# A change to a kernel

A Trainium2 kernel in raw Bass. Each change is traced through the code before it is run; then its result is given, and at the end why.

## The inputs

From the reference program:

~~~python
kernel_name = 'mk_adaln_d1_jaxref_r8_82b141'
~~~

The reference program's inputs, by name, type and shape:

~~~text
L0_attn_hidden_states: float32 [1, 1024, 512]
L0_attn_q_weight: float32 [512, 512]
L0_attn_q_scale: float32 [512]
L0_attn_k_weight: float32 [128, 512]
L0_attn_k_scale: float32 [128]
L0_attn_v_weight: float32 [128, 512]
L0_attn_v_scale: float32 [128]
L0_attn_o_weight: float32 [512, 512]
L0_attn_o_scale: float32 [512]
L0_ffn_gate_w: float32 [16, 512]
L0_ffn_w_gate_up: float32 [16, 256, 512]
L0_ffn_w_down: float32 [16, 512, 128]
L0_ffn_shared_w_gate_up: float32 [1024, 512]
L0_ffn_shared_w_down: float32 [512, 512]
L0_c: float32 [1, 512]
L0_wmod: float32 [512, 3072]
~~~

## The kernel

This version passes the check below. Parts that the changes do not touch are left out, as marked.

~~~python
import concourse.bass as bass
from concourse import mybir
from contextlib import ExitStack
P = 128
S = 1024
D = 512
KC = D // P
TT = S // P
HALF = 512
NH, NKV, DH = 32, 8, 16
G = NH // NKV
# ... lines 12 to 25 stand in the diff
    ALU, ACT, AX = mybir.AluOpType, mybir.ActivationFunctionType, mybir.AxisListType.X
    x_t = x.rearrange("(t p) n -> p t n", p=P)
    out_t = out.rearrange("(t p) n -> p t n", p=P)
    wmod_k = wmod.rearrange("(k p) n -> p k n", p=P)
    ctx = ExitStack()
    with ctx:
        def sb(name, shape, dt=f32):
# ... lines 33 to 39 stand in the diff
        r1 = sb("r1", [P, 12288])
        r2 = sb("r2", [P, TT * D])
        r3 = sb("r3", [P, TT * D])
        rx = sb("rx", [P, TT * D])
        sgu_sb = sb("sgu_sb", [P, KC, 2 * SI])
        r5 = sb("r5", [P, KC * D])
        tmp = sb("tmp", [P, 3, D])
# ... lines 47 to 71 stand in the diff
        sd_sb = r5[:].rearrange("p (k n) -> p k n", k=KC)
        asT = r2[:].rearrange("p (k n) -> p k n", k=KC)
# ... lines 74 to 80 left out
        scol = sb("scol", [P, QK_TILES])
        qk_sc = sb("qk_sc", [P, QK_TILES])
# ... lines 83 to 85 left out
        mcol = sb("mcol", [P, 2, KC])
        stats = sb("stats", [P, TT, 6])
# ... lines 88 to 98 stand in the diff
        both = c_flat[:, 256:400].rearrange("p (t e) -> p t e", e=E)
        cand = rt[:, 0:128].rearrange("p (t e) -> p t e", e=E)
        hot = rt[:, 128:416].rearrange("p (k t e) -> p k t e", k=TOPK, e=E)
        col = sb("col", [P, 6, TT])
        wcol = sb("wcol", [P, TOPK, TT])
        rev = sb("rev", [P, E])
        pos_f = sb("pos_f", [P, TOPK, TT])
# ... lines 106 to 132 stand in the diff
        h2_ready, h2_t, h2T_ready, logits = sem("h2_ready"), sem("h2_t"), sem("h2T_ready"), sem("logits")
        shift_ready, exp_ready, hot_ready, ranks = sem("shift_ready"), sem("exp_ready"), sem("hot_ready"), sem("ranks")
        pos_ready, rows_out, tile_ready = sem("pos_ready"), sem("rows_out"), sem("tile_ready")
        s_gu, s_silu, s_act, s_down, s_added = (sem(n) for n in ("s_gu", "s_silu", "s_act", "s_down", "s_added"))
        xs_in = [sem("xs_in0"), sem("xs_in1")]
        x_tr, xT_ready, gu_mm, sg_ready = sem("x_tr"), sem("xT_ready"), sem("gu_mm"), sem("sg_ready")
        act_ready, act_tr, actT_ready = sem("act_ready"), sem("act_tr"), sem("actT_ready")
        dn_mm, y_ready = sem("dn_mm"), sem("y_ready")
        y_out = [sem("y_out0"), sem("y_out1")]
        got_y = [sem("got_y0"), sem("got_y1")]
# ... lines 143 to 207 stand in the diff
                group(i * 2 + 2, 0)
# ... lines 209 to 220 stand in the diff
            sp.wait_ge(rows_out, 16 * TOPK * TT)
            def load_rows(j, b):
                sp.dma_start(xs[:, b, :], rows_d[bass.ds(j * P, P), :]).then_inc(xs_in[b], 16)
# ... lines 224 to 237 left out
        def _(pool):
# ... lines 239 to 242 left out
            pool.wait_ge(consts, 3)
            nc.gpsimd.affine_select(out=ident[:], in_=ident[:], compare_op=ALU.not_equal, fill=1.0, base=0,
                                    pattern=[[-1, P]], channel_multiplier=1).then_inc(consts, 1)
            nc.gpsimd.affine_select(out=before[:], in_=before[:], compare_op=ALU.is_gt, fill=0.0, base=0,
# ... lines 247 to 278 stand in the diff
                for k in range(TOPK):
                    nc.gpsimd.indirect_dma_start(
# ... lines 281 to 294 left out
        def _(act):
# ... lines 296 to 300 left out
            for h in range(2):
# ... lines 302 to 304 left out
                if h == 0:
                    act.wait_ge(w_in, 16)
                    nc.scalar.activation(absw, signw, ACT.Abs).then_inc(abs_ready, 1)
                    act.wait_ge(abs_ready, 1)
                    nc.scalar.activation(signw, signw, ACT.Sign).then_inc(sign_ready, 1)
            act.wait_ge(wo_in, 16)
# ... lines 311 to 323 stand in the diff
                    for i in range(2):
                        act.wait_ge(scores, g * 32 + (2 * s + i + 1))
# ... lines 326 to 387 left out
        def _(dve):
            linked = [0]
            def link(ins):
                linked[0] += 1
                ins.then_inc(dve_chain, 1)
# ... lines 393 to 410 stand in the diff
                dve.wait_ge(std_ready, h + 1)
                link(V.reciprocal(rstd[:, 4 * h:4 * h + 4], rstd[:, 4 * h:4 * h + 4]))
                for t in range(4 * h, 4 * h + 4):
                    V.tensor_scalar(xn[:, t, :], x_sb[:, t, :], mv[:, t, 0:1], rstd[:, t:t + 1],
                                    ALU.subtract, ALU.mult).then_inc(xn_ready, 1)
# ... lines 416 to 424 stand in the diff
            for n in range(2 * KC):
                half, k = divmod(n, KC)
# ... lines 427 to 456 stand in the diff
                dve.wait_ge(v_ready, half + 1)
            dve.wait_ge(w_sums, 2)
            link(V.tensor_scalar(za, ps[:, 4, :], 1.0 / D, 1e-8, ALU.mult, ALU.max))
            link(V.tensor_tensor(rows[:, 4, :], za, rows[:, 4, :], ALU.mult))
            for j in range(4):
                dve.wait_ge(mod_mm, j + 3)
                src = ps[:, 5 + j % 2, :]
                if j in (0, 3):
# ... lines 465 to 467 left out
                    ins = V.scalar_tensor_tensor(out=rows[:, j, :], in0=z, scalar=1.0, in1=za,
                                                 op0=ALU.subtract, op1=ALU.mult)
                else:
# ... lines 471 to 517 stand in the diff
                V.engine_nop().then_inc(o_mm_read, 1)
                nan_to_num(z, za, zm)
# ... lines 520 to 566 left out
            link(V.tensor_tensor(lg, ps[:, 5, 0:TT * E].rearrange("p (t e) -> p t e", e=E),
                                 cnt[:, 2, :].unsqueeze(1).to_broadcast([P, TT, E]), ALU.add))
            for k in range(TOPK):
# ... lines 570 to 576 stand in the diff
            V.tensor_copy(tile_ei[:], tile_e[:, 1, :]).then_inc(tile_ready, 1)
            for n in range(2 * KC):
# ... lines 579 to 621 left out
        def _(pe):
            T = nc.tensor
            def mm(o, lhsT, rhs, k, n):
                return T.matmul(o, lhsT, rhs, start=(k == 0), stop=(k == n - 1))
# ... lines 626 to 633 stand in the diff
            pe.wait_ge(c_ready, 2)
            for j in range(2):
                pe.wait_ge(wmod_in[j], 16)
                for n in range(KC):
                    for k in range(KC):
                        last = mm(ps[:, 3, KC * j + n:KC * j + n + 1], wmod_ring[:, j, k, n * P:(n + 1) * P],
# ... lines 640 to 642 left out
            for k in range(KC):
                last = mm(ps[:, 4, :], ones[:], absw_o[:, k, :], k, KC)
            last.then_inc(w_sums, 1)
            for n in range(2 * KC):
                half, k = divmod(n, KC)
# ... lines 648 to 676 stand in the diff
                    pe.wait_ge(mod_read, j - 3)
                for k in range(KC):
# ... lines 679 to 708 stand in the diff
                half, kt = divmod(s, TT)
                pe.wait_ge(probs_ready, g * 32 + (2 * s + 2))
                if s == 0:
                    pe.wait_ge(vg_ready, g + 1)
                if kt == 0 and not (first and half == 0):
                    pe.wait_ge(o_read, g * 2 + half)
                for hd in range(G):
                    last = T.matmul(ps[32 * hd:32 * hd + 32, 4, :], vg[:, par, kt, :],
                                    probs[:, (2 * s + hd // 2) % 4, (hd % 2) * HALF:(hd % 2 + 1) * HALF],
# ... lines 718 to 746 stand in the diff
                group(i * 2 + 2, 0)
# ... lines 748 to 755 stand in the diff
                    last = mm(ps[:, t % 2, :], oT[:, m, t * P:(t + 1) * P], signw_o[:, m, :], m, KC)
                last.then_inc(o_mm, 1)
            pe.wait_ge(gate_in, 16)
            for half in range(2):
                pe.wait_ge(h2_ready, 4 * half + 4)
                for k in range(KC):
# ... lines 762 to 764 left out
                    for t in range(4):
                        last = T.transpose(ps[:, 2 + n % 2, t * P:(t + 1) * P],
# ... lines 767 to 864 left out
def kernel(**inputs):
# ... lines 866 to 868 left out
    a = {k.removeprefix("L0_"): np.asarray(v) for k, v in inputs.items()}
    def chunks(w_t):
# ... lines 871 to 881 stand in the diff
        "wgu": a["ffn_w_gate_up"].reshape(E, 2 * I, KC, P).transpose(3, 0, 2, 1).reshape(P, E, KC * 2 * I),
# ... lines 883 to 895 left out
~~~

## The check

Each version is built for the chip and then run in the instruction-level simulator with its race detector on. The run must end, and the outputs must be finite and agree with the reference within bounds. A version can fail by a data race, a semaphore race, a deadlock, NaN or inf, wrong values, a read of memory that it has not written, or a refusal by the build. The simulator fills memory that was never written with NaN and refuses most reads of bytes that still belong to an earlier tile. The race detector takes semaphore waits and drains, with what follows from them, as order. Queue order serves between TensorE's matmuls and transposes, except in the row-tile case below; on another engine it does not order a compute instruction's write after an earlier compute instruction's read, whatever the distance. It also counts as data races, when nothing orders them, two engines on one PSUM bank and 32-partition quadrant, reads included; two matmuls from different row tiles of one tiling mode into one bank and quadrant; and two Pool instructions in which different Q7 cores both read or both write the same 16 partitions, the cores being counted from each operand's start partition. A wait on an engine's compute instruction covers its earlier compute instructions. Most reads of SBUF or PSUM bytes last written under another tensor's name are refused, padding included.

## Change 1, to the kernel above

~~~diff
--- before.py
+++ after.py
@@ -12,14 +12,20 @@
 KV = NKV * DH
 QK_TILES = (D + KV) // P
 PARTS = 3
-PAIRS = ((0, 0), (0, 1), (1, 0), (0, 2), (2, 0), (1, 1))
-KROWS = len(PAIRS) * DH
+Q_PARTS_OF = (3, 2, 1)
+KROWS = sum(Q_PARTS_OF) * DH
 AROWS = KROWS + PARTS
 E, I, TOPK = 16, 128, 2
 SI = 512
 TILES = (TOPK * S - E) // P + E
+PARTS_OUT = 32 * QK_TILES
 LN_EPS = 1e-5
 MAX_BANKS = 3
+HALF_UNITS = G * (TT // 2) * 2
+PERIOD = ([("unit", n) for n in (0, 1)] + [("transpose", 1)] + [("unit", n) for n in range(2, HALF_UNITS + 2)]
+          + [("transpose", 0)] + [("unit", n) for n in range(HALF_UNITS + 2, 2 * HALF_UNITS)])
+LEAD = 46
+assert len(PERIOD) % MAX_BANKS == 0
 BIG = 1e6
 def build(nc, x, wqkv, wo, qk_scale, v_scale, o_scale, gate, wgu, wd, sgu, sd, c, wmod, out):
     f32, bf16, i32 = mybir.dt.float32, mybir.dt.bfloat16, mybir.dt.int32
@@ -33,7 +39,10 @@
             return ctx.enter_context(nc.sbuf_tensor(name, shape, dt))
         def sem(name):
             return ctx.enter_context(nc.semaphore(name))
-        q_parts_d = nc.dram_tensor("q_parts_d", [PARTS, D + KV, S], bf16).ap()
+        q_parts_d = nc.dram_tensor("q_parts_d", [NKV, PARTS, DH, G, S], bf16).ap()
+        k_parts_d = nc.dram_tensor("k_parts_d", [PARTS, KV, S], bf16).ap()
+        o_d = nc.dram_tensor("o_d", [NKV, 2, G, 2 * DH, HALF], f32).ap()
+        inv_d = nc.dram_tensor("inv_d", [NKV, 2, G, HALF], f32).ap()
         rows_d = nc.dram_tensor("rows_d", [TILES * P, D], f32).ap()
         moe_d = nc.dram_tensor("moe_d", [TILES * P, D], f32).ap()
         wgu_sb = sb("wgu_sb", [P, E, KC * 2 * I])
@@ -47,25 +56,27 @@
         rows = sb("rows", [P, 5, D])
         c_bc = sb("c_bc", [P, KC, P])
         ident = sb("ident", [P, P])
+        identb = sb("identb", [P, P], bf16)
         before = sb("before", [P, P])
         ones = sb("ones", [P, P])
         x_sb = rx[:].rearrange("p (t n) -> p t n", n=D)
         wmod_ring = r1[:, 0:4096].rearrange("p (b k n) -> p b k n", b=2, k=KC)
-        absw = r1[:, 4096:7168].rearrange("p (k n) -> p k n", k=KC)
-        absw_o = r1[:, 7168:9216].rearrange("p (k n) -> p k n", k=KC)
-        signw = r1[:, 9216:12288].rearrange("p (k n) -> p k n", k=KC)
-        parts_st = r1[:, 4096:5632].bitcast(bf16).rearrange("p (b a n) -> p b a n", b=2, a=PARTS)
+        signw = r1[:, 4096:7168].rearrange("p (k n) -> p k n", k=KC)
+        absw = r1[:, 7168:10240].rearrange("p (k n) -> p k n", k=KC)
+        absw_o = r1[:, 10240:12288].rearrange("p (k n) -> p k n", k=KC)
+        v_sb = r1[:, 10240:12288].rearrange("p (t h n) -> p t h n", t=TT, h=NKV)
+        zq = r1[:, 8704:9728].rearrange("p (b n) -> p b n", b=2)
+        parts_st = r1[:, 7168:8704].bitcast(bf16).rearrange("p (b a n) -> p b a n", b=2, a=PARTS)
         signw_o = r5[:].rearrange("p (k n) -> p k n", k=KC)
         xn = r2[:].rearrange("p (t n) -> p t n", n=D)
         hT = r3[:].rearrange("p (k n) -> p k n", k=KC)
-        q_ring = r1[:, 0:4096].bitcast(bf16).rearrange("p (b h n) -> p b h n", b=2, h=G)
-        k_ring = r1[:, 4096:5120].bitcast(bf16).rearrange("p (b n) -> p b n", b=2)
-        ov = r1[:, 5120:6144].rearrange("p (b n) -> p b n", b=2)
-        vg = r1[:, 6144:6656].rearrange("p (b t n) -> p b t n", b=2, t=TT)
-        v_sb = r1[:, 6656:8704].rearrange("p (t h n) -> p t h n", t=TT, h=NKV)
+        q_ring = r1[:, 0:4096].bitcast(bf16).rearrange("p (b f h n) -> p b f h n", b=2, f=2, h=G)
+        k_all = r1[:, 4096:8192].bitcast(bf16).rearrange("p (h n) -> p h n", h=NKV)
+        ov = r1[:, 8192:9216].rearrange("p (b n) -> p b n", b=2)
+        vg = r1[:, 9216:9728].rearrange("p (b t n) -> p b t n", b=2, t=TT)
         probs = rx[:].rearrange("p (b n) -> p b n", b=4)
         oT = r2[:].rearrange("p (m n) -> p m n", m=KC)
-        den = r3[:].rearrange("p (m n) -> p m n", m=KC)
+        inv = r3[:].rearrange("p (m n) -> p m n", m=KC)
         wd_sb = r1[:, 0:8192].rearrange("p (e n) -> p e n", e=E)
         h2T = r1[:, 8192:12288].rearrange("p (k n) -> p k n", k=KC)
         h2 = r3[:].rearrange("p (t n) -> p t n", n=D)
@@ -88,11 +99,13 @@
         mv = sb("mv", [P, TT, 2])
         rstd = sb("rstd", [P, TT])
         gate_sb = sb("gate_sb", [P, KC, E])
-        mxh = sb("mxh", [P, 2 * G * TT])
-        mxc = sb("mxc", [P, G * TT])
+        mxh = sb("mxh", [P, 2, HALF_UNITS])
         rt = sb("rt", [P, 448])
-        mneg = rt[0:G * TT, 0:2 * P].rearrange("p (a n) -> p a n", n=P)
-        mparts = rt[0:G * TT, 2 * P:2 * P + 192].bitcast(bf16).rearrange("p (a n) -> p a n", n=P)
+        mxc = rt[:, 0:16]
+        mrest = rt[:, 16:48].rearrange("p (a n) -> p a n", a=2)
+        mcols = rt[:, 48:72].bitcast(bf16).rearrange("p (a n) -> p a n", a=PARTS)
+        mparts = rt[0:PARTS * 16, 72:200].bitcast(bf16).rearrange("p (b n) -> p b n", b=2)
+        sums = rt[:, 200:232].rearrange("p (b n) -> p b n", b=2)
         c_flat = c_bc[:].rearrange("p k n -> p (k n)")
         lg = c_flat[:, 0:128].rearrange("p (t e) -> p t e", e=E)
         pr = c_flat[:, 128:256].rearrange("p (t e) -> p t e", e=E)
@@ -106,27 +119,33 @@
         pos = sb("pos", [P, TOPK, TT], i32)
         cnt_i = c_flat[:, 400:432].bitcast(i32).rearrange("p (a e) -> p a e", e=E)
         cnt = sb("cnt", [P, 4, E])
-        tile_no = sb("tile_no", [1, TILES])
+        tile_no = rt[0:1, 416:416 + TILES]
         tile_cmp = tmp[0:1, 2, 0:TILES * E].rearrange("p (j e) -> p j e", e=E)
-        tile_e = mxh[0:1, 0:2 * TILES].rearrange("p (a n) -> p a n", a=2)
+        tile_e = mxh[0:1, :, 0:TILES]
         tile_ei = sb("tile_ei", [1, TILES], i32)
         ps = ctx.enter_context(nc.psum_tensor("ps", [P, 8, HALF], f32))
-        x_in, w_in, wo_in, small_in, c_in = (sem(n) for n in ("x_in", "w_in", "wo_in", "small_in", "c_in"))
+        w_in, wo_in, small_in, c_in = (sem(n) for n in ("w_in", "wo_in", "small_in", "c_in"))
+        x_in = [sem(f"x_in{n}") for n in range(TT // 2)]
         wmod_in = [sem("wmod_in0"), sem("wmod_in1")]
         consts, abs_ready, sign_ready, c_ready = (sem(n) for n in ("consts", "abs_ready", "sign_ready", "c_ready"))
-        w_sums, mod_mm, mod_read = sem("w_sums"), sem("mod_mm"), sem("mod_read")
+        scales_ready, w_sums, mod_mm, mod_read = sem("scales_ready"), sem("w_sums"), sem("mod_mm"), sem("mod_read")
         var_ready, std_ready, xn_ready = sem("var_ready"), sem("std_ready"), sem("xn_ready")
         h_t, hT_ready, qkv_mm, qkv_read = sem("h_t"), sem("hT_ready"), sem("qkv_mm"), sem("qkv_read")
         parts_ready, v_ready, v_ones = sem("parts_ready"), sem("v_ready"), sem("v_ones")
         parts_out = [sem("parts_out0"), sem("parts_out1")]
-        qk_in = [sem("qk_in0"), sem("qk_in1")]
+        k_in = sem("k_in")
+        q_in = [[sem(f"q_in{b}{h}") for h in range(2)] for b in range(2)]
         max_row_in = [sem("max_row_in0"), sem("max_row_in1")]
-        k_ones = sem("k_ones")
-        max_scores, max_read, max_cols = sem("max_scores"), sem("max_read"), sem("max_cols")
-        max_t, max_parts = sem("max_t"), sem("max_parts")
+        k_ones, identb_ready = sem("k_ones"), sem("identb_ready")
+        max_slot, max_read = sem("max_slot"), sem("max_read")
+        max_cols, max_parts = sem("max_cols"), sem("max_parts")
         scores, probs_ready, pv_done = sem("scores"), sem("probs_ready"), sem("pv_done")
         o_read, vg_ready = sem("o_read"), sem("vg_ready")
         o_out = [sem("o_out0"), sem("o_out1")]
+        o_in = [sem("o_in0"), sem("o_in1")]
+        sums_in = [sem("sums_in0"), sem("sums_in1")]
+        inv_out = [sem("inv_out0"), sem("inv_out1")]
+        inv_ready = sem("inv_ready")
         wgu_in, sgu_in, wd_in, sd_in = sem("wgu_in"), sem("sgu_in"), sem("wd_in"), sem("sd_in")
         gate_in, x2_in, zero_ready, zero_out = sem("gate_in"), sem("x2_in"), sem("zero_ready"), sem("zero_out")
         oT_ready, o_mm, o_mm_read = sem("oT_ready"), sem("o_mm"), sem("o_mm_read")
@@ -143,65 +162,106 @@
         out_ready, out_done = sem("out_ready"), sem("out_done")
         dve_chain, act_chain = sem("dve_chain"), sem("act_chain")
         block = ctx.enter_context(nc.Block())
-        def parity(g):
-            return g % 2
+        def slots_before(g, n):
+            if isinstance(g, int) and g == 0:
+                return n - (n > 2)
+            return g * len(PERIOD) + (n - 1)
         @block.sync
         def _(sp):
             sp.dma_start(c_sb[:], c).then_inc(c_in, 16)
             for h in range(2):
-                sp.dma_start(x_sb[:, 4 * h:4 * h + 4, :], x_t[:, 4 * h:4 * h + 4, :]).then_inc(x_in, 16)
+                for t in range(4 * h, 4 * h + 4, 2):
+                    sp.dma_start(x_sb[:, t:t + 2, :], x_t[:, t:t + 2, :]).then_inc(x_in[t // 2], 16)
                 if h == 0:
-                    sp.wait_ge(x_in, 16)
-            sp.dma_start(signw, wqkv).then_inc(w_in, 16)
+                    sp.dma_start(signw, wqkv).then_inc(w_in, 16)
+            for j in range(2):
+                sp.dma_start(wmod_ring[:, j], wmod_k[:, :, j * D:(j + 1) * D]).then_inc(wmod_in[j], 16)
             sp.dma_start(qk_sc[:], qk_scale).then_inc(small_in, 16)
             sp.dma_start(v_sc[:], v_scale.partition_broadcast(P)).then_inc(small_in, 16)
             sp.dma_start(rows[:, 4, :], o_scale.partition_broadcast(P)).then_inc(small_in, 16)
+            sp.dma_start(signw_o, wo).then_inc(wo_in, 16)
             sp.dma_start(gate_sb[:], gate).then_inc(gate_in, 16)
-            for j in range(4):
-                if j >= 2:
-                    sp.wait_ge(mod_mm, j - 1)
+            for j in range(2, 4):
+                sp.wait_ge(mod_mm, j - 1)
                 sp.dma_start(wmod_ring[:, j % 2], wmod_k[:, :, j * D:(j + 1) * D]).then_inc(wmod_in[j % 2], 16)
-                if j == 1:
-                    sp.dma_start(signw_o, wo).then_inc(wo_in, 16)
             for n in range(2 * QK_TILES):
-                half, m = divmod(n, QK_TILES)
+                m, half = divmod(n, 2)
+                cols = slice(half * HALF, (half + 1) * HALF)
                 sp.wait_ge(parts_ready, n + 1)
-                sp.dma_start(q_parts_d[:, m * P:(m + 1) * P, half * HALF:(half + 1) * HALF].rearrange("a p n -> p a n"),
-                             parts_st[:, n % 2]).then_inc(parts_out[n % 2], 16)
+                for b in range(2):
+                    r = slice(b * G * DH, (b + 1) * G * DH)
+                    dst = (k_parts_d[:, r, cols].rearrange("a p n -> p a n") if m == 0 else
+                           q_parts_d[2 * (m - 1) + b, :, :, :, cols].rearrange("a d h n -> (d h) a n"))
+                    sp.dma_start(dst, parts_st[r, n % 2]).then_inc(parts_out[n % 2], 16)
             for b in range(2):
-                sp.wait_ge(parts_out[b], 16 * QK_TILES)
-            def load_group(g, par):
-                for n, (a, b) in enumerate(PAIRS):
-                    q = q_parts_d[a, bass.ds(g * (G * DH), G * DH), :].rearrange("(h d) n -> d h n", d=DH)
-                    sp.dma_start(q_ring[DH * n:DH * n + DH, par], q).then_inc(qk_in[par], 16)
-                    sp.dma_start(k_ring[DH * n:DH * n + DH, par], q_parts_d[b, bass.ds(g * DH + D, DH), :])\
-                        .then_inc(qk_in[par], 16)
-            def load_max(g, par):
-                sp.wait_ge(max_parts, g + 1)
-                for a in range(PARTS):
-                    sp.dma_start(q_ring[KROWS + a:KROWS + a + 1, par], mparts[:, a, :]).then_inc(max_row_in[par], 16)
-            def store_o(g, par, half):
+                sp.wait_ge(parts_out[b], PARTS_OUT)
+            def load_q(g, par, half):
+                cols = slice(half * HALF, (half + 1) * HALF)
+                row = 0
+                for n in Q_PARTS_OF:
+                    sp.dma_start(q_ring[row:row + n * DH, par, half],
+                                 q_parts_d[bass.ds(g, 1), 0:n, :, :, cols].rearrange("g a d h n -> (g a d) h n"))\
+                        .then_inc(q_in[par][half], 16)
+                    row += n * DH
+            def load_max(g, par, half):
+                sp.wait_ge(max_parts, g * 2 + half + 1)
+                sp.dma_start(q_ring[KROWS:AROWS, par, half].rearrange("p h n -> p (h n)"), mparts[:, half, :])\
+                    .then_inc(max_row_in[half], 16)
+            def store_o(g, half):
                 sp.wait_ge(o_read, g * 2 + half + 1)
-                m = g // 2 if isinstance(g, int) else (g - par) // 2
-                for hd in range(G):
-                    row = par * G * DH + hd * DH
-                    for src, dst in ((32 * hd, oT), (32 * hd + DH, den)):
-                        sp.dma_start(dst[row:row + DH, bass.ds(m, 1), half * HALF:(half + 1) * HALF]
-                                     .rearrange("p a n -> p (a n)"),
-                                     ov[src:src + DH, half, :]).then_inc(o_out[half], 16)
+                sp.dma_start(o_d[bass.ds(g, 1), half].rearrange("g h r n -> (g h r) n"), ov[:, half, :])\
+                    .then_inc(o_out[half], 16)
+            def chunk_of(g, par):
+                return g // 2 if isinstance(g, int) else (g - par) // 2
+            def load_o(g, par, half):
+                sp.wait_ge(o_out[half], g * 16 + 16)
+                rows64 = slice(par * G * DH, (par + 1) * G * DH)
+                sp.dma_start(oT[rows64, bass.ds(chunk_of(g, par), 1), half * HALF:(half + 1) * HALF]
+                             .rearrange("p a n -> p (a n)"),
+                             o_d[bass.ds(g, 1), half, :, 0:DH, :].rearrange("g h d n -> (g h) d n"))\
+                    .then_inc(o_in[half], 16)
+                sp.dma_start(sums[:, half, :],
+                             o_d[bass.ds(g, 1), half, :, DH, :].rearrange("g h (c n) -> (g h) c n", n=DH))\
+                    .then_inc(sums_in[half], 16)
+            def load_inv(g, par, half):
+                sp.wait_ge(inv_ready, g * 2 + half + 1)
+                sp.dma_start(inv_d[bass.ds(g, 1), half].rearrange("g h (c n) -> (g h c) n", n=DH), sums[:, half, :])\
+                    .then_inc(inv_out[half], 16)
+                sp.wait_ge(inv_out[half], g * 16 + 16)
+                rows64 = slice(par * G * DH, (par + 1) * G * DH)
+                sp.dma_start(inv[rows64, bass.ds(chunk_of(g, par), 1), half * HALF:(half + 1) * HALF]
+                             .rearrange("p a n -> p (a n)"),
+                             inv_d[bass.ds(g, 1), half].rearrange("g h n -> (g h) n").unsqueeze(1)
+                             .to_broadcast([G, DH, HALF])).then_inc(o_in[half], 16)
             sp.wait_ge(mod_mm, 6)
-            load_group(0, 0)
-            load_group(1, 1)
-            load_max(0, 0)
+            row = 0
+            for part, n in enumerate(Q_PARTS_OF):
+                for _ in range(n):
+                    sp.dma_start(k_all[row:row + DH], k_parts_d[part].rearrange("(h d) n -> d h n", d=DH))\
+                        .then_inc(k_in, 16)
+                    row += DH
+            for g in range(2):
+                for half in range(2):
+                    load_q(g, g, half)
+            load_max(0, 0, 0)
             def group(g, par, first=False, last=False, loads=True):
                 if not first:
-                    store_o(g - 1, 1 - par, 1)
-                store_o(g, par, 0)
+                    store_o(g - 1, 1)
+                    load_o(g - 1, 1 - par, 1)
+                load_max(g, par, 1)
+                if not first:
+                    load_inv(g - 1, 1 - par, 1)
+                if loads:
+                    sp.wait_ge(scores, g * 32 + 16)
+                    load_q(g + 2, par, 0)
+                store_o(g, 0)
+                load_o(g, par, 0)
                 if not last:
-                    load_max(g + 1, 1 - par)
+                    load_max(g + 1, 1 - par, 0)
+                load_inv(g, par, 0)
                 if loads:
                     sp.wait_ge(scores, g * 32 + 32)
-                    load_group(g + 2, par)
+                    load_q(g + 2, par, 1)
             group(0, 0, first=True)
             with sp.Fori(0, 2) as i:
                 group(i * 2 + 1, 1)
@@ -209,12 +269,12 @@
             group(5, 1)
             group(6, 0, loads=False)
             group(7, 1, last=True, loads=False)
-            store_o(7, 1, 1)
+            store_o(7, 1)
+            load_o(7, 1, 1)
+            load_inv(7, 1, 1)
             sp.wait_ge(pv_done, NKV * 16)
             for h in range(2):
                 sp.dma_start(x_sb[:, 4 * h:4 * h + 4, :], x_t[:, 4 * h:4 * h + 4, :]).then_inc(x2_in, 16)
-            for half in range(2):
-                sp.wait_ge(o_out[half], NKV * 2 * G * 16)
             sp.dma_start(wd_sb, wd).then_inc(wd_in, 16)
             sp.wait_ge(o_mm, TT)
             sp.dma_start(sd_sb, sd).then_inc(sd_in, 16)
@@ -247,32 +307,44 @@
                                     pattern=[[1, P]], channel_multiplier=-1).then_inc(consts, 1)
             nc.gpsimd.iota(rev[:], pattern=[[-1, E]], base=E, channel_multiplier=0,
                            allow_small_or_imprecise_dtypes=True).then_inc(consts, 1)
-            nc.gpsimd.iota(tile_no[:], pattern=[[1, TILES]], base=0, channel_multiplier=0,
+            nc.gpsimd.iota(tile_no, pattern=[[1, TILES]], base=0, channel_multiplier=0,
                            allow_small_or_imprecise_dtypes=True).then_inc(consts, 1)
             pool.wait_ge(zero_ready, 1)
+            pool.wait_ge(consts, 6)
+            nc.gpsimd.tensor_copy(identb[:], ident[:]).then_inc(identb_ready, 1)
+            pool.wait_ge(w_sums, 2)
+            pool.wait_ge(identb_ready, 1)
+            nc.gpsimd.memset(v_sb[:, :, :, DH:2 * DH], 1.0).then_inc(v_ones, 1)
             pool.dma_start(rows_d.rearrange("(t p) n -> p t n", p=P),
                            wgu_sb[:, 0:1, 0:D].to_broadcast([P, TILES, D])).then_inc(zero_out, 16)
+            for b in range(2):
+                pool.wait_ge(parts_out[b], PARTS_OUT)
+            pool.wait_ge(mod_mm, 6)
+            pool.wait_ge(v_ones, 1)
+            nc.gpsimd.memset(k_all[KROWS:AROWS, :, :], 1.0).then_inc(k_ones, 1)
             pool.dma_start(sgu_sb[:], sgu).then_inc(sgu_in, 16)
-            pool.wait_ge(w_sums, 2)
-            nc.gpsimd.memset(v_sb[:, :, :, DH:2 * DH], 1.0).then_inc(v_ones, 1)
-            for b in range(2):
-                pool.wait_ge(parts_out[b], 16 * QK_TILES)
-            pool.wait_ge(v_ones, 1)
-            nc.gpsimd.memset(k_ring[KROWS:AROWS, :, :], 1.0).then_inc(k_ones, 1)
             pool.wait_ge(v_ready, 2)
             pool.wait_ge(k_ones, 1)
             pool.wait_ge(zero_out, 16)
             def group_v(g, par):
-                nc.gpsimd.tensor_copy(vg[:, par],
-                                      v_sb[:, :, bass.ds(g, 1), :].rearrange("p t a n -> p t (a n)"))\
+                nc.gpsimd.tensor_copy(vg[:, par], v_sb[:, :, bass.ds(g, 1), :].rearrange("p t a n -> p t (a n)"))\
                     .then_inc(vg_ready, 1)
                 pool.dma_start(wgu_sb[:, bass.ds(g * 2, 2), :], wgu[:, bass.ds(g * 2, 2), :]).then_inc(wgu_in, 16)
+            def divide(m):
+                for half in range(2):
+                    pool.wait_ge(o_in[half], m * 64 + 64)
+                    pool.wait_ge(vg_ready, 2)
+                    o = oT[:, bass.ds(m, 1), half * HALF:(half + 1) * HALF].rearrange("p a n -> p (a n)")
+                    nc.gpsimd.tensor_tensor(o, o, inv[:, bass.ds(m, 1), half * HALF:(half + 1) * HALF]
+                                            .rearrange("p a n -> p (a n)"), ALU.mult).then_inc(oT_ready, 1)
             group_v(0, 0)
             group_v(1, 1)
-            with pool.Fori(0, 3) as i:
+            with pool.Fori(0, KC - 1) as i:
                 for par in range(2):
                     pool.wait_ge(pv_done, i * 32 + (par + 1) * 16)
                     group_v(i * 2 + (par + 2), par)
+                divide(i)
+            divide(KC - 1)
             pool.wait_ge(pos_ready, 1)
             pool.wait_ge(h2_ready, TT)
             for t in range(TT):
@@ -311,13 +383,21 @@
             nc.scalar.activation(absw_o, signw_o, ACT.Abs).then_inc(abs_ready, 1)
             act.wait_ge(abs_ready, 2)
             nc.scalar.activation(signw_o, signw_o, ACT.Sign).then_inc(sign_ready, 1)
+            for n in range(2 * QK_TILES):
+                act.wait_ge(qkv_mm, n + 1)
+                if n == 0:
+                    act.wait_ge(scales_ready, 1)
+                if n >= 2:
+                    act.wait_ge(parts_ready, n - 1)
+                nc.scalar.activation(zq[:, n % 2, :], ps[:, 2 + n % 2, :], ACT.Copy,
+                                     scale=scol[:, n // 2:n // 2 + 1]).then_inc(qkv_read, 1)
             for j in range(4, 6):
                 act.wait_ge(mod_mm, j - 1)
                 act.dma_start(wmod_ring[:, j % 2], wmod_k[:, :, j * D:(j + 1) * D]).then_inc(wmod_in[j % 2], 16)
             def read_o(g, half):
                 act.wait_ge(pv_done, g * 16 + 8 * half + 8)
                 if not (isinstance(g, int) and g == 0):
-                    act.wait_ge(o_out[half], g * (2 * G * 16))
+                    act.wait_ge(o_out[half], g * 16)
                 nc.scalar.activation(ov[:, half, :], ps[:, 4, :], ACT.Copy).then_inc(o_read, 1)
             def group(g, first=False):
                 for s in range(16):
@@ -393,18 +473,17 @@
                 dve.wait_ge(dve_chain, linked[0])
             V = nc.vector
             def nan_to_num(v, a, mask):
-                link(V.tensor_scalar(mask, v, 0.0, 0.0, ALU.mult, ALU.not_equal))
-                link(V.tensor_scalar(a, v, 0.0, BIG, ALU.max, ALU.min))
-                link(V.scalar_tensor_tensor(out=a, in0=v, scalar=0.0, in1=a, op0=ALU.min, op1=ALU.add))
-                link(V.tensor_scalar(a, a, -BIG, None, ALU.max))
+                V.tensor_scalar(mask, v, 0.0, 0.0, ALU.mult, ALU.not_equal)
+                link(V.tensor_scalar(a, v, BIG, -BIG, ALU.min, ALU.max))
+                link(V.scalar_tensor_tensor(out=a, in0=v, scalar=0.0, in1=a, op0=ALU.max, op1=ALU.min))
                 link(V.copy_predicated(v, mask, a))
             z, za, zm = tmp[:, 0, :], tmp[:, 1, :], tmp[:, 2, :].bitcast(i32)
             def norm_stats(t):
                 link(V.bn_stats(stats[:, t, :], x_sb[:, t, :]))
                 link(V.bn_aggr(mv[:, t, :], stats[:, t, :]))
             for h in range(2):
-                dve.wait_ge(x_in, 16 * (h + 1))
                 for t in range(4 * h, 4 * h + 4):
+                    dve.wait_ge(x_in[t // 2], 16)
                     norm_stats(t)
                 V.tensor_scalar(rstd[:, 4 * h:4 * h + 4], mv[:, 4 * h:4 * h + 4, 1], LN_EPS, None, ALU.add)\
                     .then_inc(var_ready, 1)
@@ -416,9 +495,9 @@
             dve.wait_ge(w_sums, 1)
             dve.wait_ge(small_in, 48)
             link(V.tensor_scalar(scol[:], ps[:, 0, 0:QK_TILES], 1.0 / D, 1e-8, ALU.mult, ALU.max))
-            link(V.tensor_tensor(scol[:], scol[:], qk_sc[:], ALU.mult))
             link(V.tensor_scalar(za[:, 0:KV], ps[:, 1, 0:KV], 1.0 / D, 1e-8, ALU.mult, ALU.max))
             link(V.tensor_tensor(v_sc[:], za[:, 0:KV], v_sc[:], ALU.mult))
+            V.tensor_tensor(scol[:], scol[:], qk_sc[:], ALU.mult).then_inc(scales_ready, 1)
             dve.wait_ge(mod_mm, 2)
             for j in range(2):
                 link(V.tensor_scalar(mcol[:, j, :], ps[:, 3, KC * j:KC * j + KC], float(j), None, ALU.add))
@@ -427,30 +506,25 @@
                 dve.wait_ge(h_t, n + 1)
                 V.tensor_scalar(hT[:, k, half * HALF:(half + 1) * HALF], ps[:, n % 2, :],
                                 mcol[:, 1, k:k + 1], mcol[:, 0, k:k + 1], ALU.mult, ALU.add).then_inc(hT_ready, 1)
-            n = 0
+            for n in range(2 * QK_TILES):
+                v = zq[:, n % 2, :]
+                dve.wait_ge(qkv_read, n + 1)
+                nan_to_num(v, za, zm)
+                if n >= 2:
+                    dve.wait_ge(parts_out[n % 2], 32 * (n // 2))
+                st = parts_st[:, n % 2]
+                link(V.tensor_copy(st[:, 0, :], v))
+                link(V.tensor_tensor(v, v, st[:, 0, :], ALU.subtract))
+                link(V.tensor_copy(st[:, 1, :], v))
+                V.tensor_tensor(st[:, 2, :], v, st[:, 1, :], ALU.subtract).then_inc(parts_ready, 1)
+                dve.wait_ge(parts_ready, n + 1)
+            dve.wait_ge(w_sums, 2)
             for half in range(2):
-                for m in range(QK_TILES):
-                    u = half * (QK_TILES + 1) + m
-                    dve.wait_ge(qkv_mm, u + 1)
-                    link(V.tensor_scalar(z, ps[:, 2 + u % 2, :], scol[:, m:m + 1], None, ALU.mult))
-                    V.engine_nop().then_inc(qkv_read, 1)
-                    nan_to_num(z, za, zm)
-                    if n >= 2:
-                        dve.wait_ge(parts_out[n % 2], 16 * (n // 2))
-                    st = parts_st[:, n % 2]
-                    link(V.tensor_copy(st[:, 0, :], z))
-                    link(V.tensor_tensor(z, z, st[:, 0, :], ALU.subtract))
-                    link(V.tensor_copy(st[:, 1, :], z))
-                    ins = V.tensor_tensor(st[:, 2, :], z, st[:, 1, :], ALU.subtract)
-                    ins.then_inc(parts_ready, 1)
-                    dve.wait_ge(parts_ready, n + 1)
-                    n += 1
-                u = half * (QK_TILES + 1) + QK_TILES
+                u = 2 * QK_TILES + half
                 dve.wait_ge(qkv_mm, u + 1)
                 link(V.tensor_tensor(z.rearrange("p (t n) -> p t n", n=KV),
                                      ps[:, 2 + u % 2, :].rearrange("p (t n) -> p t n", n=KV),
                                      v_sc[:].unsqueeze(1).to_broadcast([P, 4, KV]), ALU.mult))
-                V.engine_nop().then_inc(qkv_read, 1)
                 nan_to_num(z, za, zm)
                 V.tensor_copy(v_sb[:, 4 * half:4 * half + 4, :, 0:DH],
                               z.rearrange("p (t h n) -> p t h n", t=4, h=NKV)).then_inc(v_ready, 1)
@@ -471,47 +545,57 @@
                     ins = V.tensor_scalar(rows[:, j, :], src, 1.0 if j == 2 else 0.0, None, ALU.add)
                 ins.then_inc(mod_read, 1)
                 dve.wait_ge(mod_read, j + 1)
-            def group_max(g, base):
-                for n in range(2 * G * TT):
-                    dve.wait_ge(max_scores, g * 64 + (n + 1))
-                    V.reduce_max(mxh[:, n:n + 1], ps[:, 5 + n % MAX_BANKS, :], AX).then_inc(max_read, 1)
-                dve.wait_ge(max_read, g * 64 + 64)
-                pairs = mxh[:].rearrange("p (n k) -> p n k", k=2)
-                V.tensor_tensor(mxc[:], pairs[:, :, 0], pairs[:, :, 1], ALU.max).then_inc(max_cols, 1)
-                dve.wait_ge(max_cols, g + 1)
-                dve.wait_ge(max_t, g + 1)
-                k = [0]
-                def step(ins):
-                    k[0] += 1
+            def period(g, first=False, divisors=(1, 0), wait_sent=True, chain=None):
+                for n, (kind, u) in enumerate(PERIOD):
+                    if first and (kind, u) == ("transpose", 1):
+                        continue
+                    dve.wait_ge(max_slot, slots_before(g, n) + 1)
+                    bank = ps[:, 5 + n % MAX_BANKS, :]
+                    if kind == "unit":
+                        half, u = divmod(u, HALF_UNITS)
+                        V.reduce_max(mxh[:, half, u:u + 1], bank, AX).then_inc(max_read, 1)
+                        if u == HALF_UNITS - 1:
+                            dve.wait_ge(max_read, slots_before(g, n) + 1)
+                            split_max(g, half, chain)
+                    else:
+                        read_parts(g - 1 if u else g, u, slots_before(g, n), bank, wait_sent)
+                    if n == 4 and 1 in divisors:
+                        reciprocals(g - 2, 1)
+                    if n == 37 and 0 in divisors:
+                        reciprocals(g - 1, 0)
+            def split_max(g, half, chain):
+                def step(k, ins):
                     ins.then_inc(dve_chain, 1)
-                    dve.wait_ge(dve_chain, g * 4 + (base + k[0]))
-                step(V.tensor_scalar(mneg[:, 0, :], ps[0:G * TT, 5, 0:P], -1.0, None, ALU.mult))
-                return step
-            def split_max(step, g):
-                step(V.tensor_copy(mparts[:, 0, :], mneg[:, 0, :]))
-                step(V.tensor_tensor(mneg[:, 1, :], mneg[:, 0, :], mparts[:, 0, :], ALU.subtract))
-                step(V.tensor_copy(mparts[:, 1, :], mneg[:, 1, :]))
-                V.tensor_tensor(mparts[:, 2, :], mneg[:, 1, :], mparts[:, 1, :], ALU.subtract)\
-                    .then_inc(max_parts, 1)
-                dve.wait_ge(max_parts, g + 1)
+                    dve.wait_ge(dve_chain, g * 8 + (chain + 4 * half + k))
+                if half or not isinstance(g, int) or g > 0:
+                    dve.wait_ge(max_parts, g * 2 + half)
+                pairs = mxh[:, half, :].rearrange("p (n k) -> p n k", k=2)
+                step(1, V.tensor_tensor(mxc, pairs[:, :, 0], pairs[:, :, 1], ALU.max))
+                step(2, V.tensor_scalar(mcols[:, 0, :], mxc, -1.0, None, ALU.mult))
+                step(3, V.scalar_tensor_tensor(out=mrest[:, 0, :], in0=mxc, scalar=-1.0, in1=mcols[:, 0, :],
+                                               op0=ALU.mult, op1=ALU.subtract))
+                step(4, V.tensor_copy(mcols[:, 1, :], mrest[:, 0, :]))
+                V.tensor_tensor(mcols[:, 2, :], mrest[:, 0, :], mcols[:, 1, :], ALU.subtract).then_inc(max_cols, 1)
+            def read_parts(g, half, before_it, bank, wait_sent):
+                if wait_sent:
+                    dve.wait_ge(max_row_in[half], g * 16)
+                V.tensor_copy(mparts[:, half, :], bank[0:PARTS * 16, 0:P]).then_inc(max_parts, 1)
+                dve.wait_ge(max_parts, g * 2 + half + 1)
+                V.sem_inc(max_read, 1)
+            def reciprocals(g, half):
+                dve.wait_ge(sums_in[half], g * 16 + 16)
+                V.reciprocal(sums[:, half, :], sums[:, half, :]).then_inc(inv_ready, 1)
             base = linked[0]
-            split_max(group_max(0, base), 0)
-            with dve.Fori(0, 3) as i:
-                for par in range(2):
-                    g = i * 2 + (par + 1)
-                    step = group_max(g, base)
-                    dve.wait_ge(max_row_in[par], i * 48 + 48)
-                    split_max(step, g)
-            step = group_max(NKV - 1, base)
-            dve.wait_ge(max_row_in[0], 4 * 48)
-            split_max(step, NKV - 1)
-            linked[0] = base + 4 * NKV
-            for half in range(2):
-                dve.wait_ge(o_out[half], NKV * 2 * G * 16)
-            for m in range(KC):
-                link(V.reciprocal(den[:, m, :], den[:, m, :]))
-                V.tensor_tensor(oT[:, m, :], oT[:, m, :], den[:, m, :], ALU.mult).then_inc(oT_ready, 1)
-            dve.wait_ge(oT_ready, KC)
+            period(0, first=True, divisors=(), wait_sent=False, chain=base)
+            period(1, divisors=(0,), wait_sent=False, chain=base)
+            with dve.Fori(2, NKV) as g:
+                period(g, chain=base)
+            dve.wait_ge(max_slot, slots_before(NKV, 2) + 1)
+            read_parts(NKV - 1, 1, slots_before(NKV, 2), ps[:, 5 + 2, :], True)
+            reciprocals(NKV - 2, 1)
+            reciprocals(NKV - 1, 0)
+            reciprocals(NKV - 1, 1)
+            linked[0] = base + 8 * NKV
             for t in range(TT):
                 dve.wait_ge(o_mm, t + 1)
                 link(V.tensor_tensor(z, ps[:, t % 2, :], rows[:, 4, :], ALU.mult))
@@ -570,7 +654,7 @@
                 link(V.tensor_tensor(cand, lg, hot[:, k, 0:TT, :], ALU.mult))
                 link(V.tensor_reduce(pos_f[:, k, :], cand, AX, ALU.add))
             V.tensor_copy(pos[:], pos_f[:]).then_inc(pos_ready, 1)
-            link(V.tensor_tensor(tile_cmp, tile_no[:].unsqueeze(2).to_broadcast([1, TILES, E]), cnt[0:1, 1, :].unsqueeze(1).to_broadcast([1, TILES, E]),
+            link(V.tensor_tensor(tile_cmp, tile_no.unsqueeze(2).to_broadcast([1, TILES, E]), cnt[0:1, 1, :].unsqueeze(1).to_broadcast([1, TILES, E]),
                                  ALU.is_ge))
             link(V.tensor_reduce(tile_e[:, 0, :], tile_cmp, AX, ALU.add))
             link(V.tensor_scalar(tile_e[:, 1, :], tile_e[:, 0, :], float(E - 1), None, ALU.min))
@@ -626,8 +710,9 @@
             pe.wait_ge(consts, 5)
             pe.wait_ge(abs_ready, 1)
             for m in range(QK_TILES):
+                w = D if m == 0 else (m - 1) * P
                 for k in range(KC):
-                    mm(ps[:, 0, m:m + 1], absw[:, k, m * P:(m + 1) * P], ones[:, 0:1], k, KC)
+                    mm(ps[:, 0, m:m + 1], absw[:, k, w:w + P], ones[:, 0:1], k, KC)
             for k in range(KC):
                 last = mm(ps[:, 1, 0:KV], ones[:], absw[:, k, D + KV:], k, KC)
             last.then_inc(w_sums, 1)
@@ -648,29 +733,30 @@
                 if k == 0:
                     pe.wait_ge(xn_ready, 4 * half + 4)
                 if n == 0:
-                    pe.wait_ge(dve_chain, 2 * TT + 2 + 4)
+                    pe.wait_ge(scales_ready, 1)
                 if n >= 2:
                     pe.wait_ge(hT_ready, n - 1)
                 for t in range(4):
                     last = T.transpose(ps[:, n % 2, t * P:(t + 1) * P], xn[:, 4 * half + t, k * P:(k + 1) * P], ident[:])
                 last.then_inc(h_t, 1)
             pe.wait_ge(sign_ready, 1)
-            for half in range(2):
-                pe.wait_ge(hT_ready, KC * (half + 1))
-                for m in range(QK_TILES + 1):
-                    u = half * (QK_TILES + 1) + m
-                    if u >= 2:
-                        pe.wait_ge(qkv_read, u - 1)
-                    o = ps[:, 2 + u % 2, :]
-                    if m < QK_TILES:
+            for u in range(2 * QK_TILES + 2):
+                m, half = divmod(u, 2)
+                if u < 2:
+                    pe.wait_ge(hT_ready, KC * (half + 1))
+                else:
+                    pe.wait_ge(qkv_read, u - 1)
+                o = ps[:, 2 + u % 2, :]
+                if m < QK_TILES:
+                    w = D if m == 0 else (m - 1) * P
+                    for k in range(KC):
+                        last = mm(o, signw[:, k, w:w + P], hT[:, k, half * HALF:(half + 1) * HALF], k, KC)
+                else:
+                    for t in range(4):
                         for k in range(KC):
-                            last = mm(o, signw[:, k, m * P:(m + 1) * P], hT[:, k, half * HALF:(half + 1) * HALF], k, KC)
-                    else:
-                        for t in range(4):
-                            for k in range(KC):
-                                a = half * HALF + t * P
-                                last = mm(o[:, t * KV:(t + 1) * KV], hT[:, k, a:a + P], signw[:, k, D + KV:], k, KC)
-                    last.then_inc(qkv_mm, 1)
+                            a = half * HALF + t * P
+                            last = mm(o[:, t * KV:(t + 1) * KV], hT[:, k, a:a + P], signw[:, k, D + KV:], k, KC)
+                last.then_inc(qkv_mm, 1)
             for j in range(2, 6):
                 pe.wait_ge(wmod_in[j % 2], 16 * (j // 2 + 1))
                 if j >= 4:
@@ -679,30 +765,41 @@
                     last = mm(ps[:, 5 + j % 2, :], c_bc[:, k, :], wmod_ring[:, j % 2, k, :], k, KC)
                 last.then_inc(mod_mm, 1)
             pe.wait_ge(mod_read, 4)
-            def max_scores_of(g, par, n, first=False):
-                hd, t, kh = n // (2 * TT), (n // 2) % TT, n % 2
-                if n == 0:
-                    pe.wait_ge(qk_in[par], 16 * 2 * len(PAIRS) * (g // 2 + 1) if isinstance(g, int)
-                               else (g - par) * 96 + 192)
-                if n >= MAX_BANKS:
-                    pe.wait_ge(max_read, g * 64 + (n - MAX_BANKS + 1))
-                elif n == 0 and not first:
-                    pe.wait_ge(max_parts, g)
-                T.matmul(ps[:, 5 + n % MAX_BANKS, :], q_ring[0:KROWS, par, hd, t * P:(t + 1) * P],
-                         k_ring[0:KROWS, par, kh * HALF:(kh + 1) * HALF], start=True, stop=True)\
-                    .then_inc(max_scores, 1)
-            def max_transpose(g):
-                pe.wait_ge(max_cols, g + 1)
-                T.transpose(ps[0:G * TT, 5, 0:P], mxc[:], ident[:]).then_inc(max_t, 1)
+            def max_slots(g, par, start, count, first=False):
+                for n in range(start, min(start + count, len(PERIOD))):
+                    kind, u = PERIOD[n]
+                    if first and (kind, u) == ("transpose", 1):
+                        continue
+                    if not first:
+                        pe.wait_ge(max_read, slots_before(g, n) + (1 - MAX_BANKS))
+                    elif n >= MAX_BANKS:
+                        pe.wait_ge(max_read, slots_before(g, n - MAX_BANKS) + (n != 5))
+                    bank = ps[:, 5 + n % MAX_BANKS, :]
+                    if kind == "unit":
+                        half, v = divmod(u, HALF_UNITS)
+                        hd, t, kh = v // TT, half * (TT // 2) + (v // 2) % (TT // 2), v % 2
+                        if v == 0:
+                            pe.wait_ge(q_in[par][half], q_loads(g, par))
+                        T.matmul(bank, q_ring[0:KROWS, par, half, hd, (t % 4) * P:(t % 4 + 1) * P],
+                                 keys(g, 0, KROWS, kh * HALF, HALF), start=True, stop=True).then_inc(max_slot, 1)
+                    else:
+                        pe.wait_ge(max_cols, (g * 2 if u else g * 2 + 1))
+                        T.matmul(bank[0:PARTS * 16, 0:P], mcols.rearrange("p a n -> p (a n)"),
+                                    identb[:], start=True, stop=True).then_inc(max_slot, 1)
+            def keys(g, row, rows_, col, n):
+                return k_all[row:rows_, bass.ds(g, 1), col:col + n].rearrange("p a n -> p (a n)")
+            def q_loads(g, par):
+                per = 16 * len(Q_PARTS_OF)
+                return per * (g // 2 + 1) if isinstance(g, int) else (g - par) * (per // 2) + per
             def score(g, par, s, i, first=False):
                 half, kt = divmod(s, TT)
-                if s == 0 and i == 0:
-                    pe.wait_ge(max_row_in[par], 48 * (g // 2 + 1) if isinstance(g, int) else (g - par) * 24 + 48)
+                if kt == 0 and i == 0:
+                    pe.wait_ge(max_row_in[half], g * 16 + 16)
                 if not (first and s == 0):
                     pe.wait_ge(probs_ready, g * 32 + (2 * s + i - 1))
                 for j in range(2):
-                    last = T.matmul(ps[:, 2 * i + j, :], k_ring[0:AROWS, par, kt * P:(kt + 1) * P],
-                                    q_ring[0:AROWS, par, 2 * i + j, half * HALF:(half + 1) * HALF],
+                    last = T.matmul(ps[:, 2 * i + j, :], keys(g, 0, AROWS, kt * P, P),
+                                    q_ring[0:AROWS, par, half, 2 * i + j, :],
                                     start=True, stop=True)
                 last.then_inc(scores, 1)
             def pv(g, par, s, first=False):
@@ -718,29 +815,36 @@
                                     start=(kt == 0), stop=(kt == TT - 1))
                 last.then_inc(pv_done, 1)
             def group(g, par, first=False, last=False):
-                n = 0
-                def maxima(count):
-                    nonlocal n
+                done = 0
+                def slots(count):
+                    nonlocal done
                     for _ in range(count):
-                        if not last and n < 2 * G * TT:
-                            max_scores_of(g + 1, 1 - par, n)
-                            n += 1
+                        n = LEAD + done
+                        done += 1
+                        if n < len(PERIOD):
+                            max_slots(g, par, n, 1, first=first)
+                        elif n - len(PERIOD) < (3 if last else LEAD):
+                            n -= len(PERIOD)
+                            if not last:
+                                max_slots(g + 1, 1 - par, n, 1)
+                            elif n == 2:
+                                max_slots(g + 1, 1 - par, n, 1)
                 for s in range(16):
                     score(g, par, s, 0, first)
-                    maxima(2)
+                    slots(2)
                     score(g, par, s, 1, first)
-                    maxima(2)
+                    slots(2)
                     if s > 0:
                         pv(g, par, s - 1, first)
                     elif not first:
                         pv(g - 1, 1 - par, 15)
-                    maxima(1)
-                    if s == 13 and not last:
-                        max_transpose(g + 1)
+                    if s % 8 == 3:
+                        slots(1)
+                slots(len(PERIOD) - done)
             pe.wait_ge(k_ones, 1)
-            for n in range(2 * G * TT):
-                max_scores_of(0, 0, n, first=True)
-            max_transpose(0)
+            pe.wait_ge(k_in, 16 * sum(Q_PARTS_OF))
+            pe.wait_ge(identb_ready, 1)
+            max_slots(0, 0, 0, LEAD, first=True)
             group(0, 0, first=True)
             with pe.Fori(0, 3) as i:
                 group(i * 2 + 1, 1)
@@ -748,8 +852,9 @@
             group(NKV - 1, 1, last=True)
             pv(NKV - 1, 1, 15)
             pe.wait_ge(sign_ready, 2)
-            pe.wait_ge(oT_ready, KC)
             for t in range(TT):
+                if t % 4 == 0:
+                    pe.wait_ge(oT_ready, 2 * KC - 1 + t // 4)
                 if t >= 2:
                     pe.wait_ge(o_mm_read, t - 1)
                 for m in range(KC):
@@ -871,11 +976,13 @@
         return w_t.reshape(-1, P, w_t.shape[-1]).transpose(1, 0, 2)
     def columns(v):
         return v.reshape(-1, P).T
+    def by_group(v):
+        return v.reshape(NKV, G, DH, -1).transpose(0, 2, 1, 3).reshape(v.shape)
     arrays = {
         "x": a["attn_hidden_states"].reshape(S, D),
-        "wqkv": chunks(np.concatenate([a["attn_q_weight"], a["attn_k_weight"], a["attn_v_weight"]]).T),
+        "wqkv": chunks(np.concatenate([by_group(a["attn_q_weight"]), a["attn_k_weight"], a["attn_v_weight"]]).T),
         "wo": chunks(a["attn_o_weight"].T),
-        "qk_scale": columns(np.concatenate([a["attn_q_scale"], a["attn_k_scale"]])),
+        "qk_scale": columns(np.concatenate([a["attn_k_scale"], by_group(a["attn_q_scale"])])),
         "v_scale": a["attn_v_scale"],
         "o_scale": a["attn_o_scale"],
         "gate": chunks(a["ffn_gate_w"].T),
~~~

### Trace

1. The hunks in order.
 - Constants: `PERIOD`, `LEAD = 46`, `HALF_UNITS` and `PARTS_OUT`.
 - DRAM scratch: `q_parts_d` is reshaped; `k_parts_d`, `o_d` and `inv_d` are new.
 - `r1`/`rt` views: `zq`, `k_all`, `mcols`, `mparts`, `sums`, `tile_no`; new tensor `identb`.
 - Semaphores: `max_slot`, `q_in`, `k_in`, `o_in`, `sums_in`, `inv_out`, `inv_ready`, `scales_ready`.
 - `slots_before` is added.
 - SP: load order, parts stores, `load_q`, `load_max`, `load_o`, `load_inv`.
 - Pool: `identb`, memsets, `divide`.
 - ACT: evacuates QKV banks 2 and 3 into `zq`; the `o_out` count changes.
 - DVE: `nan_to_num`, the QKV splits, `period`, `split_max`, `read_parts`, `reciprocals`.
 - PE: column order, `max_slots`, `score`, `group`, and the wait before the output projection.
 - Host: `by_group`.

2. Sizes. `HALF_UNITS` = 4·4·2 = 32. `PERIOD` holds units 0 and 1 at n=0,1, `("transpose", 1)` at n=2, units 2..33 at n=3..34, `("transpose", 0)` at n=35 and units 34..63 at n=36..65. Its length is 66, which 3 divides. In `rt`, `mxc` is 0:16, `mrest` 16:48, `mcols` 48:72, `mparts` 72:200, `sums` 200:232 and `tile_no` 416:447 of 448. The router's `hot` ends at 416, so `tile_no` survives. SBUF growth is small: `identb` adds 256 bytes, while `mxc` and `tile_no` lose their own tensors.

3. Do `zq` and `parts_st` overwrite `absw` while PE reads it? ACT waits `scales_ready`, which DVE raises after `w_sums` reaches 1. DVE writes `parts_st` later still. `v_sb` replaces `absw_o`; both writers wait for `w_sums` 2. Refilling `zq[:, n % 2]` waits for `parts_ready, n - 1`, the last reader of trip n-2. Closed.

4. Is QKV bank reuse ordered without the V-part increments? Trips u=10 and 11 wait for `qkv_read` 9 and 10, while ACT makes ten increments. Banks 2 and 3 are next written by scores, which depend on maxima that DVE takes after reading V. Closed.

5. `nan_to_num` drops the link on the mask. The next linked waits cover that earlier DVE instruction before `copy_predicated`. For v=-3, a=-3 and min(max(-3,0),-3) = -3; for +inf the result is BIG. The values hold.

6. Layout. Q rows in a group become d·4+h, matching `"a d h n -> (d h) a n"`. Query parts (0,1,2),(0,1),(0) meet key parts 0,0,0,1,1,2, the same six pairs. The scale columns put K first, as does `w = D if m == 0`. The parts stores give 32 per trip and five trips per parity, 160 = `PARTS_OUT`.

7. `identb` is written by Pool after `consts` 6, and PE waits for `identb_ready`. The transpose is a bf16 matmul into fp32 PSUM [48,128] within one bank, copied into bf16 `mparts`. Each operand is legal. The Trainium skill's "PSUM" page says a matmul output fits one bank of 512 fp32 columns; this one has 128.

8. Is `mparts` overwritten while a DMA reads it when `wait_sent=False`? `read_parts(1, 0)` is at n=35 of period 1, issued by PE in group 0 at s=13. PE had already waited for `max_row_in[0]` 16 at s=0, and DVE waits for `max_slot` from that later matmul. The order follows through PE.

9. Slot counts at the start. For g=0, n=2 is skipped, so period 0 makes 65 increments. `slots_before(0,3)` = 2 and `slots_before(0,65)` = 64. On PE, n=3 waits for `max_read` 1, n=5 waits for 2 (its bank is fresh) and n=6 waits for 3. For g=1, n=0: `slots_before` = 66-1 = 65, and PE waits for 63, which frees bank 5 from n=63 of period 0. These agree.

10. A middle trip, group G. PE issues 4 slots per s, plus one at s=3 and at s=11, 66 in all. Period G+1's n=2 comes at s=5, so `read_parts(G,1)` and `load_max(G,1)` can serve s=8. Its n=4 also falls in s=5, releasing `load_inv(G-1,1)`. Its n=37 is at s=13, after `pv` of s=7 was issued at s=8, so `reciprocals(G,0)` can get `sums_in`. No cycle in the middle. `inv_ready` rises in the order (0,0),(0,1),(1,0), as its waits expect.

11. Chain counts: each period has 4·2 steps, and `g * 8 + (chain + 4 * half + k)` agrees, with `linked[0] = base + 8 * NKV` afterwards. `divide(m)` waits for `o_in` m·64+64: two groups, two DMAs each, 16 apiece. Closed.

12. The last trip. `group(NKV - 1, 1, last=True)` issues the remaining n=46..65 of period 7. `max_slot` then totals 65 + 7·66 = 527. Next, n-66 runs through 0, 1 and 2 under `elif n - len(PERIOD) < (3 if last else LEAD)`. Inside, `if not last:` is false and `elif n == 2:` issues only the transpose. The slots n=0 and n=1 of period 8 issue nothing. Is that missing pair removed from the waits?

13. On PE, the wait is `slots_before(8, 2) + (1 - MAX_BANKS)` = (528+1)-2 = 527. DVE's `max_read` also totals 527 after period 7, so the matmul runs and raises `max_slot` to 528. On DVE, after the loop: `dve.wait_ge(max_slot, slots_before(NKV, 2) + 1)`, that is 8·66+1+1 = 530. `slots_before` special-cases only g=0. Could later slots add two? The rest of the group has n-66 ≥ 3, which issues nothing, and `slots(len(PERIOD) - done)` is `slots(0)`. Only `max_slots` increments `max_slot`. The semaphore stops at 528 against a wait for 530.

14. Consequence: `read_parts(7, 1)` never runs, so `max_parts` stays at 15. SP in `load_max(7, par, 1)` waits for 16. PE at s=8 of group 7 waits for `max_row_in[1]` at 7·16+16 = 128 and gets 112. ACT and Pool then starve as well. No other path releases DVE.

15. Weighing: the printed memory reuses examined are ordered. Runtime-indexed rearranges and `V.sem_inc` are minor build risks. The two missing increments are certain on every schedule. The forecast is that the run stops in the last attention group with DVE, SP and PE waiting for ever.

Verdict before the run: it deadlocks (chance of passing: 3 in 100).

### Result

The version failed with a semaphore race.

~~~text
SemaphoreRace: SP (I-336) increments semaphore 150:o_in0 from 64 to 80 and is not ordered after Pool (I-603)'s wait for it >= 64, which can be met by SP (I-131) (incremented it to 16), SP (I-138) (incremented it to 32), SP (I-236) (incremented it to 48), SP (I-259) (incremented it to 64) and also by SP (I-138) (incremented it to 32), SP (I-236) (incremented it to 48), SP (I-259) (incremented it to 64) and this update: on hardware the wait may pass after either.
~~~

## Trying a fix

The message concerns `o_in[0]`. Each group adds 32 per half: 16 from `load_o`, 16 from `load_inv`. Pool's `divide(0)` waits for 64, counting groups 0 and 1. SP never waits for `o_in`, so for the detector group 2's `load_o` can take it to 80 while group 0's `load_o` (likely SP I-131, the one missing from the second list) is unfinished; 48 + 16 also gives 64. Waiting for `sums_in` and `inv_out` does not order the `o_in` increments for the detector. The new `load_o` set this off; both halves share it. SP must wait for all `g * 32` before group g's DMAs, which covers every `divide`; making SP wait for Pool would stall more.

Step 13's shortage stands behind it: `max_slot` ends at 528, DVE wants 530. The skipped two slots must leave that wait.

~~~diff
--- before.py
+++ after.py
@@ -215,4 +215,6 @@
                 return g // 2 if isinstance(g, int) else (g - par) // 2
             def load_o(g, par, half):
+                if not (isinstance(g, int) and g == 0):
+                    sp.wait_ge(o_in[half], g * 32)
                 sp.wait_ge(o_out[half], g * 16 + 16)
                 rows64 = slice(par * G * DH, (par + 1) * G * DH)
@@ -591,5 +593,5 @@
             with dve.Fori(2, NKV) as g:
                 period(g, chain=base)
-            dve.wait_ge(max_slot, slots_before(NKV, 2) + 1)
+            dve.wait_ge(max_slot, slots_before(NKV, 2) - 1)
             read_parts(NKV - 1, 1, slots_before(NKV, 2), ps[:, 5 + 2, :], True)
             reciprocals(NKV - 2, 1)
~~~

All earlier `o_in` increments of a half total exactly `g * 32`, so SP's wait needs every one, and later increments follow them. Their DMAs are already issued, hence no new cycle. The DVE wait becomes 529 - 1 = 528, met by the last transpose, which frees `max_parts` 16 and SP's tail. The remaining risk is a hidden fault after group 2, in the runtime-indexed loops or the attention tail; the printed counts there agree. Chance of passing: 77 in 100.

The patched version passed the check.

The run confirms that both edits together pass; it tested neither alone, and the patched version was not run on a chip. The `o_in` wait cures the race for both halves. The try's 80 is not reached while group 0's `load_o` is unfinished: with its 16 missing, group 2's `load_o` takes the count from 48 to 64. At odd g it is more order than needed, since `divide` counts whole pairs. That making SP wait for Pool "would stall more" is untested.

## Why change 1 failed

An increment beyond the count is safe when it is ordered after the wait, or after all the increments that the wait counts; the message names one with neither. The Trainium skill's "DMA: Bandwidth & Descriptors" agrees: DMAs in flight on one semaphore can fill the count before an earlier one has landed.

Before the change DVE waited for the whole of `NKV * 2 * G * 16` on `o_out[half]`, past which nothing was due, and ACT's wait before refilling `ov` held back each next store.

The second rule: a wait's count may include only increments that are issued. Whether a chip could multiply stale `oT` bytes was not run.

The trace in hindsight. Step 11 went wrong. "`divide(m)` waits for `o_in` m·64+64: two groups, two DMAs each, 16 apiece. Closed." It counted the increments due before the wait and did not ask about the next. Placing `load_o(2, 0, 0)` against `group_v(i * 2 + (par + 2), par)`, which precedes `divide(i)`, would have shown the fifth increment unordered. Step 10's finding of no cycle in the middle did not test this.

Steps 12 to 14 hold on recount. That hang is a second fault which no run showed by itself: the race was reported first, at group 2's load, and the patched version mends both, with `slots_before(NKV, 2) - 1`, which is 528. Step 15 ranked the hang first without asking whether an earlier semaphore wait was sound.

To carry over. When several DMAs or other instructions raise one counting semaphore, find the first increment beyond each waited value and the line that keeps it behind the waiter or behind all the increments counted, especially when the consumer has been moved behind the instruction that releases later producers.
